# Load and mask entries at the head of the software-pipelined trip order, in a two-layer graph-attention kernel with hand-placed semaphores

A Trainium2 kernel in raw Bass, reviewed for correctness before it was run.

## The reference

~~~python
import numpy as np
import jax
import jax.numpy as jnp
def _softmax(x, axis=-1):
    return jax.nn.softmax(x, axis=axis)
def _gelu(x):
    return jax.nn.gelu(x, approximate=True)
def _silu(x):
    return jax.nn.silu(x)
def _sigmoid(x):
    return jax.nn.sigmoid(x)
def _layernorm(x, axis=-1, eps=1e-05):
    m = jnp.mean(x, axis=axis, keepdims=True)
    v = jnp.var(x, axis=axis, keepdims=True)
    return (x - m) / jnp.sqrt(v + eps)
def _scatter_add(tgt, idx, src, axis=0):
    return tgt.at[idx].add(src)
def _segment_sum(src, seg, n):
    return jax.ops.segment_sum(src, seg, n)
kernel_name = 'mk_adj_seq_d2_adj_r2_57dde2'
def setup_inputs(seed: int=0):
    np.random.seed(seed)
    _w = jnp.asarray
    def _rec_inputs():
        import jax
        import jax.numpy as jnp
        _gk = jax.random.key(seed)
        x = -0.0002928 + 1 * jax.random.normal(jax.random.fold_in(_gk, 1), (128, 128, 256), jnp.float32)
        _w = (1.0 + jnp.arange(128, dtype=jnp.float32)) ** (-0.5)
        _w = _w / _w.mean()
        _pij = jnp.clip(0.125 * _w[:, None] * _w[None, :], 0.0, 1.0)
        _a = jax.random.uniform(jax.random.fold_in(_gk, 2), (128, 128, 128)) < _pij
        adj = _a.astype(jnp.int32)
        return (x, adj)
    x, adj = _rec_inputs()
    def _L0_gnn_setup():
        import jax, jax.numpy as jnp
        import numpy as np
        HIDDEN = 256
        NHEADS = 8
        ALPHA = 0.1
        NUM_HOP = 4
        MASK_VAL = -16384.0
        LN_EPS = 1e-05
        key = jax.random.key(seed)
        ks = jax.random.split(key, 10)
        B, N, H = (8, 512, HIDDEN)
        s = 1.0 / np.sqrt(H)
        x = jax.random.normal(ks[0], (B, N, H), dtype=jnp.float32)
        adj = jax.random.randint(ks[1], (B, N, N), 0, 2, dtype=jnp.int32)
        Wq = jax.random.uniform(ks[2], (H, H), jnp.float32, -s, s)
        bq = jax.random.uniform(ks[3], (H,), jnp.float32, -s, s)
        Wk = jax.random.uniform(ks[4], (H, H), jnp.float32, -s, s)
        bk = jax.random.uniform(ks[5], (H,), jnp.float32, -s, s)
        Wv = jax.random.uniform(ks[6], (H, H), jnp.float32, -s, s)
        bv = jax.random.uniform(ks[7], (H,), jnp.float32, -s, s)
        gamma = jnp.ones((H,), jnp.float32)
        beta = jnp.zeros((H,), jnp.float32)
        return {'x': x, 'adj': adj, 'Wq': Wq, 'bq': bq, 'Wk': Wk, 'bk': bk, 'Wv': Wv, 'bv': bv, 'gamma': gamma, 'beta': beta}
    _L0_gnn_all = _L0_gnn_setup()
    _L0_gnn_in = {k: v for k, v in _L0_gnn_all.items() if k in ('Wq', 'bq', 'Wk', 'bk', 'Wv', 'bv', 'gamma', 'beta')}
    del _L0_gnn_all
    def _L1_gnn_setup():
        import jax, jax.numpy as jnp
        import numpy as np
        B, S, D, H = (2, 1024, 256, 8)
        HD = D // H
        EPS = 1e-05
        def _ln(x, g, b):
            mu = jnp.mean(x, axis=-1, keepdims=True)
            var = jnp.mean((x - mu) ** 2, axis=-1, keepdims=True)
            return (x - mu) * jax.lax.rsqrt(var + EPS) * g + b
        key = jax.random.key(seed)
        ks = jax.random.split(key, 16)
        x = jax.random.normal(ks[0], (B, S, D), dtype=jnp.float32)
        adj = jax.random.randint(ks[1], (B, S, S), 0, 2, dtype=jnp.int32)
        adj = adj.at[:, jnp.arange(S), jnp.arange(S)].set(1)
        edge_attr = jax.random.normal(ks[2], (B, S, S), dtype=jnp.float32)
        sc = 1.0 / np.sqrt(D)
        p = lambda k, shp: jax.random.normal(k, shp, dtype=jnp.float32) * sc
        return {'x': x, 'adj_matrix': adj, 'edge_attr_matrix': edge_attr, 'ln1_g': jnp.ones((D,)), 'ln1_b': jnp.zeros((D,)), 'ln2_g': jnp.ones((D,)), 'ln2_b': jnp.zeros((D,)), 'wq': p(ks[3], (D, D)), 'bq': jnp.zeros((D,)), 'wk': p(ks[4], (D, D)), 'bk': jnp.zeros((D,)), 'wv': p(ks[5], (D, D)), 'bv': jnp.zeros((D,)), 'wo': p(ks[6], (D, D)), 'bo': jnp.zeros((D,)), 'w1': p(ks[7], (D, 4 * D)), 'b1': jnp.zeros((4 * D,)), 'w2': p(ks[8], (4 * D, D)), 'b2': jnp.zeros((D,))}
    _L1_gnn_all = _L1_gnn_setup()
    _L1_gnn_in = {k: v for k, v in _L1_gnn_all.items() if k in ('ln1_g', 'ln1_b', 'ln2_g', 'ln2_b', 'wq', 'bq', 'wk', 'bk', 'wv', 'bv', 'wo', 'bo', 'w1', 'b1', 'w2', 'b2')}
    del _L1_gnn_all
    return {'x': x, 'adj': adj, 'L0_gnn_Wq': _L0_gnn_in['Wq'], 'L0_gnn_bq': _L0_gnn_in['bq'], 'L0_gnn_Wk': _L0_gnn_in['Wk'], 'L0_gnn_bk': _L0_gnn_in['bk'], 'L0_gnn_Wv': _L0_gnn_in['Wv'], 'L0_gnn_bv': _L0_gnn_in['bv'], 'L0_gnn_gamma': _L0_gnn_in['gamma'], 'L0_gnn_beta': _L0_gnn_in['beta'], 'L1_gnn_ln1_g': _L1_gnn_in['ln1_g'], 'L1_gnn_ln1_b': _L1_gnn_in['ln1_b'], 'L1_gnn_ln2_g': _L1_gnn_in['ln2_g'], 'L1_gnn_ln2_b': _L1_gnn_in['ln2_b'], 'L1_gnn_wq': _L1_gnn_in['wq'], 'L1_gnn_bq': _L1_gnn_in['bq'], 'L1_gnn_wk': _L1_gnn_in['wk'], 'L1_gnn_bk': _L1_gnn_in['bk'], 'L1_gnn_wv': _L1_gnn_in['wv'], 'L1_gnn_bv': _L1_gnn_in['bv'], 'L1_gnn_wo': _L1_gnn_in['wo'], 'L1_gnn_bo': _L1_gnn_in['bo'], 'L1_gnn_w1': _L1_gnn_in['w1'], 'L1_gnn_b1': _L1_gnn_in['b1'], 'L1_gnn_w2': _L1_gnn_in['w2'], 'L1_gnn_b2': _L1_gnn_in['b2']}
def reference(x, adj, L0_gnn_Wq, L0_gnn_bq, L0_gnn_Wk, L0_gnn_bk, L0_gnn_Wv, L0_gnn_bv, L0_gnn_gamma, L0_gnn_beta, L1_gnn_ln1_g, L1_gnn_ln1_b, L1_gnn_ln2_g, L1_gnn_ln2_b, L1_gnn_wq, L1_gnn_bq, L1_gnn_wk, L1_gnn_bk, L1_gnn_wv, L1_gnn_bv, L1_gnn_wo, L1_gnn_bo, L1_gnn_w1, L1_gnn_b1, L1_gnn_w2, L1_gnn_b2):
    import jax
    import jax.numpy as jnp
    def _L0_gnn_ref(x, adj, Wq, bq, Wk, bk, Wv, bv, gamma, beta):
        import jax, jax.numpy as jnp
        import numpy as np
        HIDDEN = 256
        NHEADS = 8
        ALPHA = 0.1
        NUM_HOP = 4
        MASK_VAL = -16384.0
        LN_EPS = 1e-05
        B, N, H = x.shape
        u = H // NHEADS
        q = x @ Wq.T + bq
        k = x @ Wk.T + bk
        v = x @ Wv.T + bv
        qh = q.reshape(B, N, NHEADS, u).transpose(0, 2, 1, 3)
        kh = k.reshape(B, N, NHEADS, u).transpose(0, 2, 1, 3)
        vh = v.reshape(B, N, NHEADS, u).transpose(0, 2, 1, 3)
        scores = jnp.einsum('bhnd,bhmd->bhnm', qh, kh)
        mask = (adj == 0)[:, None, :, :]
        scores = jnp.where(mask, MASK_VAL, scores)
        pros = jax.nn.softmax(scores, axis=-1)
        z_init = vh
        z = z_init
        for _ in range(NUM_HOP):
            z = (1.0 - ALPHA) * jnp.einsum('bhnm,bhmd->bhnd', pros, z) + ALPHA * z_init
        h_prime = z.transpose(0, 2, 1, 3).reshape(B, N, H)
        y = x + h_prime
        mu = jnp.mean(y, axis=-1, keepdims=True)
        var = jnp.mean((y - mu) ** 2, axis=-1, keepdims=True)
        return (y - mu) / jnp.sqrt(var + LN_EPS) * gamma + beta
    def _L1_gnn_ref(x, adj_matrix, edge_attr_matrix, ln1_g, ln1_b, ln2_g, ln2_b, wq, bq, wk, bk, wv, bv, wo, bo, w1, b1, w2, b2):
        import jax, jax.numpy as jnp
        import numpy as np
        B, S, D, H = (2, 1024, 256, 8)
        HD = D // H
        EPS = 1e-05
        def _ln(x, g, b):
            mu = jnp.mean(x, axis=-1, keepdims=True)
            var = jnp.mean((x - mu) ** 2, axis=-1, keepdims=True)
            return (x - mu) * jax.lax.rsqrt(var + EPS) * g + b
        b, s, d = x.shape
        residual = x
        nx = _ln(x, ln1_g, ln1_b)
        q = (nx @ wq + bq).reshape(b, s, H, HD).transpose(0, 2, 1, 3)
        k = (nx @ wk + bk).reshape(b, s, H, HD).transpose(0, 2, 1, 3)
        v = (nx @ wv + bv).reshape(b, s, H, HD).transpose(0, 2, 1, 3)
        adjf = adj_matrix.astype(jnp.float32)
        bias = jnp.where(adj_matrix > 0, 0.1 * edge_attr_matrix * adjf, -jnp.inf)[:, None]
        scores = jnp.einsum('bhqd,bhkd->bhqk', q, k) / np.sqrt(HD) + bias
        attn = jax.nn.softmax(scores, axis=-1)
        out = jnp.einsum('bhqk,bhkd->bhqd', attn, v)
        out = out.transpose(0, 2, 1, 3).reshape(b, s, d)
        x1 = residual + (out @ wo + bo)
        n2 = _ln(x1, ln2_g, ln2_b)
        mlp = jax.nn.gelu(n2 @ w1 + b1, approximate=False) @ w2 + b2
        return x1 + mlp
    x = _L0_gnn_ref(x, adj, L0_gnn_Wq, L0_gnn_bq, L0_gnn_Wk, L0_gnn_bk, L0_gnn_Wv, L0_gnn_bv, L0_gnn_gamma, L0_gnn_beta)
    x = _L1_gnn_ref(x, adj, adj, L1_gnn_ln1_g, L1_gnn_ln1_b, L1_gnn_ln2_g, L1_gnn_ln2_b, L1_gnn_wq, L1_gnn_bq, L1_gnn_wk, L1_gnn_bk, L1_gnn_wv, L1_gnn_bv, L1_gnn_wo, L1_gnn_bo, L1_gnn_w1, L1_gnn_b1, L1_gnn_w2, L1_gnn_b2)
    return x
_drawn_inputs = setup_inputs
def setup_inputs(seed=0):
    import zlib
    import numpy as np
    out = dict(_drawn_inputs(seed))
    spreads = {'L0_gnn_gamma': (1.0, 0.2),
     'L0_gnn_beta': (0.0, 0.1),
     'L1_gnn_ln1_g': (1.0, 0.2),
     'L1_gnn_ln1_b': (0.0, 0.1),
     'L1_gnn_ln2_g': (1.0, 0.2),
     'L1_gnn_ln2_b': (0.0, 0.1),
     'L1_gnn_bq': (0.0, 0.267),
     'L1_gnn_bk': (0.0, 0.8),
     'L1_gnn_bv': (0.0, 0.1),
     'L1_gnn_bo': (0.0, 0.1),
     'L1_gnn_b1': (0.0, 0.1),
     'L1_gnn_b2': (0.0, 0.1)}
    factors = {'L0_gnn_bq': 5.774, 'L0_gnn_bk': 8.0}
    for name, (base, spread) in spreads.items():
        noise = np.random.default_rng([zlib.crc32(name.encode()), seed]).standard_normal(out[name].shape)
        drawn = base * np.exp(spread * noise) if base else spread * noise
        out[name] = jnp.asarray(drawn.astype(out[name].dtype))
    for name, factor in factors.items():
        out[name] = (out[name] * factor).astype(out[name].dtype)
    return out
~~~

## The kernel before

This version deadlocked:

~~~text
DeadlockException: Deadlock detected!
simulate(): machine quiescent with 61 timeline(s) still parked — deadlock:
  core 0 I-2372: parked on DeviceAcquire { device: Engine { engine: Activation, component: WAIT_STAGE }, role: OTHER, parts: DeviceParts { mask: 65535, mode: 0 } }
  core 0 I-2372: parked on SemWait { wait: SyncWait { sync_type: semaphore, id: 182, ant_name: Some("s_masked_mA00"), wait_mode: sem_ge_imm, wait_value: Some(1), wait_reg: None }, receive_overhead_ns: 8 }
  core 0 I-2373: parked on DeviceAcquire { device: Engine { engine: Activation, component: WAIT_STAGE }, role: OTHER, parts: DeviceParts { mask: 65535, mode: 0 } }
  core 0 I-2374: parked on DeviceAcquire { device: Engine { engine: Activation, component: WAIT_STAGE }, role: OTHER, parts: DeviceParts { mask: 65535, mode: 0 } }
  core 0 I-2375: parked on DeviceAcquire { device: Engine { engine: Activation, component: WAIT_STAGE }, role: OTHER, parts: DeviceParts { mask: 65535, mode: 0 } }
  core 0 I-2377: parked on DeviceAcquire { device: Engine { engine: Activation, component: WAIT_STAGE }, role: OTHER, parts: DeviceParts { mask: 65535, mode: 0 } }
  core 0 I-2378: parked on DeviceAcquire { device: Engine { engine: Activation, component: WAIT_STAGE }, role: OTHER, parts: DeviceParts { mask: 65535, mode: 0 } }
  core 0 I-2379: parked on DeviceAcquire { device: Engine { engine: Activation, component: ISSUE_QUEUE }, role: OTHER, parts: DeviceParts { mask: 65535, mode: 0 } }
[cut]
~~~

~~~python
from contextlib import ExitStack
import numpy as np
import concourse.bass as bass
from concourse import mybir
ALU = mybir.AluOpType
ACT = mybir.ActivationFunctionType
F32 = mybir.dt.float32
F32R = mybir.dt.float32r
I32 = mybir.dt.int32
P = 128
H = 256
C = H // P
NH = 8
HD = H // NH
HR = P // HD
FF = 4 * H
FC = FF // P
FP = FC // 2
GB = 2
T = GB * P
RING = 4
HOPS = 4
ALPHA = 0.1
KEEP = 1.0 - ALPHA
EPS = 1e-5
MASKED = -1e30
HIGHEST = 3e38
ORDER = """
lt/0 laA/0 lx/0 msA/0 laB/1 msB/1
sA0/1 mA00/1 mA01/1 sA1/1 eA00/1 eA01/1 mA10/1 mA11/1 rA0/1 eA10/1 eA11/1 rA1/1
n1/2 tB/2 qB/2 kB/2 sB0/2 mB00/2 mB01/2 d0/3 eB00/2 eB01/2 sB1/2 mB10/2 mB11/2 rB0/2 pA00/1 pA01/1 vA/1 xv/1
pA10/1 pA11/1 eB10/2 eB11/2 rB1/2 d1/3 st/3
z0/1 vB/2 h0/1 pB00/2 pB01/2 z1/1 pB10/2 pB11/2 h1/1 pv/2 z2/1 xs/0 o/2 h2/1 y2/2 z3/1 n2/2 h3/1 y0/1 tC/2
u0/2 n0/1 u1/2 u2/2 y1/1 u3/2 qA/0 kA/0
"""
KINDS = {"lt": ("load_turned",), "lx": ("load_x",), "xs": ("split_x",),
         "xv": ("shares",), "tB": ("turn", "B"), "tC": ("turn", "C"), "pv": ("attend",), "o": ("output",),
         "y0": ("spread", 0), "y1": ("spread", 1), "y2": ("spread", 2), "n0": ("norm", 0), "n1": ("norm", 1),
         "n2": ("norm", 2), "st": ("store",)}
for _l in "AB":
    for _n in "qk":
        KINDS[f"{_n}{_l}"] = ("project", _n, _l)
    KINDS[f"v{_l}"] = ("values", _l)
    KINDS[f"la{_l}"] = ("load_adj", _l)
    KINDS[f"ms{_l}"] = ("masks", _l)
    for _b in range(GB):
        KINDS[f"s{_l}{_b}"] = ("scores", _l, _b)
        KINDS[f"r{_l}{_b}"] = ("recip", _l, _b)
        for _h in range(2):
            KINDS[f"m{_l}{_b}{_h}"] = ("maxima", _l, _b, _h)
            KINDS[f"e{_l}{_b}{_h}"] = ("exps", _l, _b, _h)
            KINDS[f"p{_l}{_b}{_h}"] = ("turn_probs", _l, _b, _h)
for _k in range(HOPS):
    KINDS[f"z{_k}"] = ("hop", _k)
    KINDS[f"h{_k}"] = ("turn_back", _k)
for _f in range(FP):
    KINDS[f"u{_f}"] = ("up", _f)
for _b in range(GB):
    KINDS[f"d{_b}"] = ("down", _b)
ENTRIES = [(t.split("/")[0], int(t.split("/")[1])) for t in ORDER.split()]
NAMES = [n for n, _ in ENTRIES]
LAG = dict(ENTRIES)
DEPTH = max(LAG.values())
assert sorted(NAMES) == sorted(KINDS)
RINGED = ("turn", "project", "values", "turn_probs", "hop", "turn_back", "attend", "output", "up", "down")
RING_ORDER = [n for n in NAMES if KINDS[n][0] in RINGED]
BANK = {n: i % RING for i, n in enumerate(RING_ORDER)}
SCORE_ORDER = [n for n in NAMES if KINDS[n][0] == "scores"]
UNIT = {(l, b): 2 * "AB".index(l) + b for l in "AB" for b in range(GB)}
class Body:
    def __init__(self, i, pairs=None):
        self.i, self.pairs = i, pairs
        self.names = [n for n in NAMES if self.runs(n)]
        self.counts = {}
    def runs(self, name, back=0):
        return self.pairs is None or 0 <= self.i - back - LAG[name] < self.pairs
    def pair(self, name):
        return self.i - LAG[name]
    def count(self, name, back=0):
        n = 1 - LAG[name] - back
        if n not in self.counts:
            self.counts[n] = self.i + n
        return self.counts[n]
    def before(self, order, name, apart):
        at, back = order.index(name), 0
        while True:
            at -= apart
            while at < 0:
                at, back = at + len(order), back + 1
            if self.pairs is None or self.runs(order[at], back):
                return order[at], back
            if self.i - back < 0:
                return None, 0
def build(nc, x, xT, adj, WqT, bq, WkT, bk, WvT, bv, gamma, beta, ln1_g, ln1_b, ln2_g, ln2_b,
          wq, lbq, wk, lbk, wv, lbv, wo, bo, w1, b1, w2, b2, out):
    G = x.shape[0] // GB
    assert x.shape[1:] == (P, H) and x.shape[0] % GB == 0 and G > DEPTH + 2
    x_v = x.rearrange("(g b) n h -> g n b h", b=GB)
    xT_v = xT.rearrange("g (c p) n -> g p c n", p=P)
    adj_v = adj.rearrange("(g b) n m -> g n b m", b=GB)
    out_v = out.rearrange("(g b) n h -> g n b h", b=GB)
    with ExitStack() as ctx:
        def sb(name, shape, dt=F32):
            return ctx.enter_context(nc.sbuf_tensor(name, shape, dt))
        def sem(name):
            return ctx.enter_context(nc.semaphore(name))
        def parts(name, shape):
            return sb(name + "_high", shape, F32R), sb(name + "_low", shape, F32R)
        wA = {n: parts(f"wA_{n}", [P, C, H]) for n in "qkv"}
        wB = {n: parts(f"wB_{n}", [P, C, H]) for n in "qkv"}
        wo_p = parts("wo", [P, C, H])
        w1_p = parts("w1", [P, C, FF])
        w2_p = parts("w2", [P, FC, H])
        colA = {n: sb(f"colA_{n}", [P, C]) for n in "qk"}
        colB = {n: sb(f"colB_{n}", [P, C]) for n in "qk"}
        b1_col = sb("b1_col", [P, FC])
        g1_col, h1_col = sb("g1_col", [P, C]), sb("h1_col", [P, C])
        g2_col, h2_col = sb("g2_col", [P, C]), sb("h2_col", [P, C])
        bvA_row, bvB_row = sb("bvA_row", [P, H]), sb("bvB_row", [P, H])
        gamma_row, beta_row = sb("gamma_row", [P, H]), sb("beta_row", [P, H])
        bo_row, b2_row = sb("bo_row", [P, H]), sb("b2_row", [P, H])
        ident = sb("ident", [P, P])
        ones = sb("ones", [P, P])
        h1_wide = sb("h1_wide", [P, C, P])
        SPARES = 16
        spare = sb("spare", [P, SPARES])
        tenth, eps, minus_half = sb("tenth", [P, 1]), sb("eps", [P, 1]), sb("minus_half", [P, 1])
        x_sb = sb("x_sb", [P, GB, H])
        xT_sb = sb("xT_sb", [P, C, T])
        adj_sb = {l: sb(f"adj_{l}", [P, GB, P], I32) for l in "AB"}
        mask = {l: sb(f"mask_{l}", [P, GB, P]) for l in "AB"}
        mask_t = sb("mask_t", [P, GB, P])
        inT = {l: parts(f"inT_{l}", [P, C, T]) for l in "ABC"}
        qT = {l: sb(f"qT_{l}", [P, C, T]) for l in "AB"}
        kT = {l: sb(f"kT_{l}", [P, C, T]) for l in "AB"}
        v = {l: sb(f"v_{l}", [P, GB, H]) for l in "AB"}
        xv = sb("xv", [P, GB, H])
        z = sb("z", [P, GB, H])
        y = sb("y", [P, GB, H])
        x1 = sb("x1", [P, GB, H])
        probs = sb("probs", [P, 2 * GB, NH, P])
        negmax = sb("negmax", [P, 2 * GB, NH])
        sums, scaled, rinv = (sb(n, [P, 2 * GB, NH]) for n in ("sums", "scaled", "rinv"))
        probsT = {l: sb(f"probsT_{l}", [P, GB, NH, P]) for l in "AB"}
        zT = sb("zT", [P, GB, C, P])
        oT = parts("oT", [P, GB, C, P])
        x1b = sb("x1b", [P, GB, H])
        nx, n2 = sb("nx", [P, GB, H]), sb("n2", [P, GB, H])
        x2 = sb("x2", [P, GB, H])
        hidden = sb("hidden", [P, 2, 2, T])
        hT = parts("hT", [P, FC, T])
        stats = [sb(f"stats_{n}", [P, GB, 6]) for n in range(3)]
        moments = [sb(f"moments_{n}", [P, GB, 2]) for n in range(3)]
        rstd = [sb(f"rstd_{n}", [P, GB, 1]) for n in range(3)]
        raw = probs[:, :, :, :].rearrange("p a h n -> p (a h n)")
        rawA, rawB = ({n: raw[:, (3 * l + m) * C * H:(3 * l + m + 1) * C * H].rearrange("p (c n) -> p c n", c=C)
                       for m, n in enumerate("qkv")} for l in range(2))
        wo_raw = raw[:, 6 * C * H:7 * C * H].rearrange("p (c n) -> p c n", c=C)
        w1_raw = probsT["A"][:, :, :, :].rearrange("p b h n -> p (b h n)").rearrange("p (c n) -> p c n", c=C)
        w2_raw = probsT["B"][:, :, :, :].rearrange("p b h n -> p (b h n)").rearrange("p (c n) -> p c n", c=FC)
        score_ps = ctx.enter_context(nc.psum_tensor("score_ps", [P, HR, 512], F32))
        ring_ps = ctx.enter_context(nc.psum_tensor("ring_ps", [P, RING, 512], F32))
        s_weights = sem("s_weights")
        s_const0 = sem("s_const0")
        s_const = sem("s_const")
        s_wide = sem("s_wide")
        s_fold = sem("s_fold")
        s_ready = sem("s_ready")
        s_x, s_xT, s_stored = sem("s_x"), sem("s_xT"), sem("s_stored")
        s_adj = {l: sem(f"s_adj_{l}") for l in "AB"}
        s_full = {n: sem(f"s_full_{n}") for n in NAMES if KINDS[n][0] in RINGED + ("scores",)}
        s_out = {n: sem(f"s_out_{n}") for n in RING_ORDER}
        s_high = {n: sem(f"s_high_{n}") for n in NAMES if KINDS[n][0] in ("turn", "attend")}
        s_masked = {n: sem(f"s_masked_{n}") for n in NAMES if KINDS[n][0] == "maxima"}
        s_exp = {n: sem(f"s_exp_{n}") for n in NAMES if KINDS[n][0] == "exps" and KINDS[n][3] == 1}
        s_rinv = {n: sem(f"s_rinv_{n}") for n in NAMES if KINDS[n][0] == "recip"}
        s_scaled = sem("s_scaled")
        s_probs = {n: (sem(f"s_probs_{n}0"), sem(f"s_probs_{n}1")) for n in NAMES if KINDS[n][0] == "recip"}
        s_xhigh, s_split = sem("s_xhigh"), sem("s_split")
        s_maskT = sem("s_maskT")
        s_mask = {l: sem(f"s_mask_{l}") for l in "AB"}
        s_cv, s_xv = sem("s_cv"), sem("s_xv")
        s_stats = [sem(f"s_stats{n}") for n in range(3)]
        s_moments = [sem(f"s_moments{n}") for n in range(3)]
        s_shifted = [sem(f"s_shifted{n}") for n in range(3)]
        s_rstd = [sem(f"s_rstd{n}") for n in range(3)]
        s_yn, s_yg, s_x1, s_nx, s_n2 = sem("s_yn"), sem("s_yg"), sem("s_x1"), sem("s_nx"), sem("s_n2")
        s_x1b, s_x2b = sem("s_x1b"), sem("s_x2b")
        s_h_high = {n: sem(f"s_h_high_{n}") for n in NAMES if KINDS[n][0] == "up"}
        s_h_low = {n: sem(f"s_h_low_{n}") for n in NAMES if KINDS[n][0] == "up"}
        def run(eng, steps):
            for i in range(DEPTH + 1):
                steps(Body(i, G))
            with eng.Fori(DEPTH + 1, G) as i:
                steps(Body(i))
            for i in range(G, G + DEPTH):
                steps(Body(i, G))
        def ring(name):
            return ring_ps[:, BANK[name], :]
        def walk(body, does):
            for name in body.names:
                kind = KINDS[name]
                if kind[0] in does:
                    does[kind[0]](name, *kind[1:])
        block = ctx.enter_context(nc.Block())
        @block.sync
        def _(sp):
            loads = [(rawA["q"], WqT), (rawA["k"], WkT), (rawA["v"], WvT), (rawB["q"], wq), (rawB["k"], wk), (rawB["v"], wv),
                     (wo_raw, wo), (w1_raw, w1), (w2_raw, w2)]
            cols = [(colA["q"], bq), (colA["k"], bk), (colB["q"], lbq), (colB["k"], lbk), (b1_col, b1),
                    (g1_col, ln1_g), (h1_col, ln1_b), (g2_col, ln2_g), (h2_col, ln2_b)]
            rows = [(bvA_row, bv), (bvB_row, lbv), (gamma_row, gamma), (beta_row, beta), (bo_row, bo), (b2_row, b2)]
            for t, w in loads:
                sp.dma_start(t[:, :, :], w.rearrange("(c p) n -> p c n", p=P)).then_inc(s_weights, 16)
            for t, w in cols:
                sp.dma_start(t[:, :], w.rearrange("(c p) -> p c", p=P), allow_slow_non_contiguous=True).then_inc(s_weights, 16)
            for t, w in rows:
                sp.dma_start(t[:, :], w.partition_broadcast(P)).then_inc(s_weights, 16)
            def steps(body):
                def load_turned(name):
                    if body.runs("xs", 1):
                        sp.wait_ge(s_split, body.count("xs", 1))
                    sp.dma_start(xT_sb[:, :, :], xT_v[body.pair(name)]).then_inc(s_xT, 16)
                def load_adj(name, l):
                    back = 1 + LAG[name] - LAG["ms" + l]
                    if body.runs("ms" + l, back):
                        sp.wait_ge(s_mask[l], body.count("ms" + l, back))
                    sp.dma_start(adj_sb[l][:, :, :], adj_v[body.pair(name)]).then_inc(s_adj[l], 16)
                def load_x(name):
                    back = 1 + LAG["lx"] - LAG["xv"]
                    if body.runs("xv", back):
                        sp.wait_ge(s_xv, body.count("xv", back))
                    sp.dma_start(x_sb[:, :, :], x_v[body.pair(name)]).then_inc(s_x, 16)
                def store(name):
                    for b in range(GB):
                        sp.wait_ge(s_out[f"d{b}"], body.pair(name) + 1)
                        sp.dma_start(out_v[body.pair(name)][:, b, :], x2[:, b, :]).then_inc(s_stored, 16)
                walk(body, {"load_turned": load_turned, "load_adj": load_adj, "load_x": load_x, "store": store})
            run(sp, steps)
            sp.wait_ge(s_stored, 16 * GB * G)
        WEIGHTS = 16 * (9 + 9 + 6)
        @block.tensor
        def _(pe):
            pe.wait_ge(s_weights, WEIGHTS)
            pe.wait_ge(s_wide, 1)
            for n, (w, h, m) in enumerate([(rawB["q"], h1_col, c) for c in range(C)] + [(rawB["k"], h1_col, c) for c in range(C)]
                                          + [(w1_raw, h2_col, f) for f in range(FC)]):
                for kc in range(C):
                    last_mm = pe.matmul(ring_ps[:, 0, n:n + 1], w[:, kc, m * P:(m + 1) * P], h[:, kc:kc + 1],
                                        start=(kc == 0), stop=(kc == C - 1))
            for kc in range(C):
                last_mm = pe.matmul(ring_ps[:, 1, 0:H], h1_wide[:, kc, :], rawB["v"][:, kc, :],
                                    start=(kc == 0), stop=(kc == C - 1))
            last_mm.then_inc(s_fold, 1)
            pe.wait_ge(s_ready, 1)
            pe.wait_ge(s_const, 1)
            def steps(body):
                def take(name):
                    old, back = body.before(RING_ORDER, name, RING)
                    if old:
                        pe.wait_ge(s_out[old], body.count(old, back))
                def out_of(name):
                    pe.wait_ge(s_out[name], body.count(name, LAG_BACK[name]))
                def emptied(name, of):
                    pe.wait_ge(s_out[of], body.count(name))
                def by_parts(dst, left, right, chunks):
                    pairs = [(kc, a, b) for kc in range(chunks) for a, b in ((0, 0), (0, 1), (1, 0))]
                    for n, (kc, a, b) in enumerate(pairs):
                        mm = pe.matmul(dst, left(a, kc), right(b, kc), start=(n == 0), stop=(n == len(pairs) - 1))
                    return mm
                def turn(name, l):
                    src, ready = (nx, s_nx) if l == "B" else (n2, s_n2)
                    pe.wait_ge(ready, body.count(name))
                    take(name)
                    for c in range(C):
                        for b in range(GB):
                            at = (c * GB + b) * P
                            mm = pe.transpose(ring(name)[:, at:at + P], src[:, b, c * P:(c + 1) * P], ident[:, :])
                    mm.then_inc(s_full[name], 1)
                def input_ready(name, l):
                    if l == "A":
                        pe.wait_ge(s_split, body.count(name))
                    else:
                        emptied(name, "tB")
                def project(name, n, l):
                    input_ready(name, l)
                    take(name)
                    w = (wA if l == "A" else wB)[n]
                    for c in range(C):
                        mm = by_parts(ring(name)[:, c * T:(c + 1) * T], lambda a, kc: w[a][:, kc, c * P:(c + 1) * P],
                                      lambda a, kc: inT[l][a][:, kc, :], C)
                    mm.then_inc(s_full[name], 1)
                def values(name, l):
                    input_ready(name, l)
                    take(name)
                    w = (wA if l == "A" else wB)["v"]
                    for b in range(GB):
                        mm = by_parts(ring(name)[:, b * H:(b + 1) * H], lambda a, kc: inT[l][a][:, kc, b * P:(b + 1) * P],
                                      lambda a, kc: w[a][:, kc, :], C)
                    mm.then_inc(s_full[name], 1)
                def scores(name, l, b):
                    emptied(name, "q" + l)
                    emptied(name, "k" + l)
                    old, back = body.before(SCORE_ORDER, name, 1)
                    if old:
                        pe.wait_ge(s_masked[f"m{old[1:]}1"], body.count(old, back))
                    for h in range(NH):
                        r, c = h % HR, h // HR
                        mm = pe.matmul(score_ps[:, r, c * P:(c + 1) * P],
                                       qT[l][r * HD:(r + 1) * HD, c, b * P:(b + 1) * P],
                                       kT[l][r * HD:(r + 1) * HD, c, b * P:(b + 1) * P], start=True, stop=True)
                    mm.then_inc(s_full[name], 1)
                def turn_probs(name, l, b, half):
                    pe.wait_ge(s_probs[f"r{l}{b}"][half], body.count(name))
                    take(name)
                    for r in range(HR):
                        mm = pe.transpose(ring(name)[:, r * P:(r + 1) * P], probs[:, UNIT[l, b], half * HR + r, :], ident[:, :])
                    mm.then_inc(s_full[name], 1)
                def mix(name, src, prT):
                    take(name)
                    for b in range(GB):
                        for h in range(NH):
                            r, c = h % HR, h // HR
                            mm = pe.matmul(ring(name)[r * HD:(r + 1) * HD, (b * C + c) * P:(b * C + c + 1) * P],
                                           src[:, b, h * HD:(h + 1) * HD], prT[:, b, h, :], start=True, stop=True)
                    mm.then_inc(s_full[name], 1)
                def hop(name, k):
                    if k:
                        emptied(name, f"h{k - 1}")
                    else:
                        emptied(name, "vA")
                        for half in range(2):
                            for b in range(GB):
                                emptied(name, f"pA{b}{half}")
                    mix(name, z if k else v["A"], probsT["A"])
                def turn_back(name, k):
                    emptied(name, f"z{k}")
                    take(name)
                    for b in range(GB):
                        for c in range(C):
                            at = (b * C + c) * P
                            mm = pe.transpose(ring(name)[:, at:at + P], zT[:, b, c, :], ident[:, :])
                    mm.then_inc(s_full[name], 1)
                def attend(name):
                    emptied(name, "vB")
                    for half in range(2):
                        for b in range(GB):
                            emptied(name, f"pB{b}{half}")
                    mix(name, v["B"], probsT["B"])
                def output(name):
                    emptied(name, "pv")
                    take(name)
                    for b in range(GB):
                        mm = by_parts(ring(name)[:, b * H:(b + 1) * H], lambda a, kc: oT[a][:, b, kc, :],
                                      lambda a, kc: wo_p[a][:, kc, :], C)
                    mm.then_inc(s_full[name], 1)
                def up(name, f):
                    if f == 0:
                        emptied(name, "tC")
                    take(name)
                    for i in range(2):
                        mm = by_parts(ring(name)[:, i * T:(i + 1) * T],
                                      lambda a, kc: w1_p[a][:, kc, (2 * f + i) * P:(2 * f + i + 1) * P],
                                      lambda a, kc: inT["C"][a][:, kc, :], C)
                    mm.then_inc(s_full[name], 1)
                def down(name, b):
                    take(name)
                    pairs = [(f, a, c) for f in range(FC) for a, c in ((0, 0), (0, 1), (1, 0))]
                    for n, (f, a, c) in enumerate(pairs):
                        if b == 0 and n % 6 == 0:
                            pe.wait_ge(s_h_low[f"u{f // 2}"], body.count(name))
                        mm = pe.matmul(ring(name)[:, 0:H], hT[a][:, f, b * P:(b + 1) * P], w2_p[c][:, f, :],
                                       start=(n == 0), stop=(n == len(pairs) - 1))
                    mm.then_inc(s_full[name], 1)
                walk(body, {"turn": turn, "project": project, "values": values, "scores": scores, "turn_probs": turn_probs,
                            "hop": hop, "turn_back": turn_back, "attend": attend, "output": output, "up": up, "down": down})
            run(pe, steps)
        @block.scalar
        def _(act):
            act.wait_ge(s_weights, WEIGHTS)
            act.wait_ge(s_ready, 1)
            def steps(body):
                def full(name):
                    act.wait_ge(s_full[name], body.count(name))
                def turn(name, l):
                    full(name)
                    act.activation(inT[l][0][:, :, :], ring(name).rearrange("p (c n) -> p c n", c=C),
                                   ACT.Copy).then_inc(s_high[name], 1)
                def project(name, n, l):
                    full(name)
                    dst, col = (qT if n == "q" else kT)[l], (colA if l == "A" else colB)[n]
                    scale = HD ** -0.5 if (n, l) == ("q", "B") else 1.0
                    for c in range(C):
                        e = act.activation(dst[:, c, :], ring(name)[:, c * T:(c + 1) * T], ACT.Identity, bias=col[:, c:c + 1],
                                           scale=scale)
                    e.then_inc(s_out[name], 1)
                def exps(name, l, b, half):
                    u = UNIT[l, b]
                    act.wait_ge(s_masked[f"m{l}{b}{half}"], body.count(name))
                    for h in range(half * HR, (half + 1) * HR):
                        e = act.activation(probs[:, u, h, :], probs[:, u, h, :], ACT.Exp, bias=negmax[:, u, h:h + 1],
                                           scale=-1.0, accum_out=sums[:, u, h:h + 1])
                    if half == 1:
                        e.then_inc(s_exp[name], 1)
                def turn_probs(name, l, b, half):
                    if half == 0:
                        full(name)
                        act.activation(probsT[l][:, b, 0:HR, :], ring(name).rearrange("p (h n) -> p h n", h=HR),
                                       ACT.Copy).then_inc(s_out[name], 1)
                def hop(name, k):
                    full(name)
                    act.activation(zT[:, :, :, :], ring(name).rearrange("p (b c n) -> p b c n", b=GB, c=C),
                                   ACT.Copy).then_inc(s_out[name], 1)
                def attend(name):
                    full(name)
                    act.activation(oT[0][:, :, :, :], ring(name).rearrange("p (b c n) -> p b c n", b=GB, c=C),
                                   ACT.Copy).then_inc(s_high[name], 1)
                def up(name, f):
                    full(name)
                    if f >= 2:
                        act.wait_ge(s_h_low[f"u{f - 2}"], body.count(name))
                    for i in range(2):
                        e = act.activation(hidden[:, f % 2, i, :], ring(name)[:, i * T:(i + 1) * T], ACT.Gelu,
                                           bias=b1_col[:, 2 * f + i:2 * f + i + 1])
                    e.then_inc(s_out[name], 1)
                walk(body, {"turn": turn, "project": project, "exps": exps, "turn_probs": turn_probs, "hop": hop,
                            "attend": attend, "up": up})
            run(act, steps)
        @block.vector
        def _(dve):
            dve.wait_ge(s_weights, WEIGHTS)
            dve.wait_ge(s_const, 1)
            for kc in range(C):
                w = dve.tensor_scalar(h1_wide[:, kc, :], ones[:, :], h1_col[:, kc:kc + 1], None, ALU.mult)
            w.then_inc(s_wide, 1)
            dve.wait_ge(s_fold, 1)
            for n, c in (("q", 0), ("k", C)):
                dve.tensor_tensor(colB[n][:, :], ring_ps[:, 0, c:c + C], colB[n][:, :], ALU.add)
            dve.tensor_tensor(b1_col[:, :], ring_ps[:, 0, 2 * C:2 * C + FC], b1_col[:, :], ALU.add)
            dve.tensor_tensor(bvB_row[:, :], ring_ps[:, 1, 0:H], bvB_row[:, :], ALU.add).then_inc(s_wide, 1)
            dve.wait_ge(s_wide, 2)
            dve.tensor_scalar(colB["q"][:, :], colB["q"][:, :], HD ** -0.5, None, ALU.mult)
            for kc in range(C):
                for n in "qkv":
                    dve.tensor_scalar(rawB[n][:, kc, :], rawB[n][:, kc, :], g1_col[:, kc:kc + 1], None, ALU.mult)
                w = dve.tensor_scalar(w1_raw[:, kc, :], w1_raw[:, kc, :], g2_col[:, kc:kc + 1], None, ALU.mult)
            w.then_inc(s_wide, 1)
            dve.wait_ge(s_wide, 3)
            split = ([(rawA[n], wA[n]) for n in "qkv"] + [(rawB[n], wB[n]) for n in "qkv"]
                     + [(wo_raw, wo_p), (w1_raw, w1_p), (w2_raw, w2_p)])
            for raw_w, (w_high, w_low) in split:
                w = dve.tensor_copy(w_high[:, :, :], raw_w[:, :, :])
            w.then_inc(s_wide, 1)
            dve.wait_ge(s_wide, 4)
            for raw_w, (w_high, w_low) in split:
                w = dve.tensor_tensor(w_low[:, :, :], raw_w[:, :, :], w_high[:, :, :], ALU.subtract)
            w.then_inc(s_ready, 1)
            dve.wait_ge(s_ready, 1)
            def steps(body):
                spares = iter(range(SPARES))
                def wait_apart():
                    n = next(spares)
                    dve.memset(spare[:, n:n + 1], 0.0)
                def full(name):
                    dve.wait_ge(s_full[name], body.count(name))
                def masks(name, l):
                    dve.wait_ge(s_adj[l], 16 * (body.pair(name) + 1))
                    if l == "A":
                        dve.tensor_scalar(mask[l][:, :, :], adj_sb[l][:, :, :], 0.0, MASKED, ALU.is_equal, ALU.mult)\
                           .then_inc(s_mask[l], 1)
                    else:
                        dve.tensor_scalar(mask_t[:, :, :], adj_sb[l][:, :, :], 0.0, MASKED, ALU.is_le, ALU.mult)
                        dve.scalar_tensor_tensor(out=mask[l][:, :, :], in0=adj_sb[l][:, :, :], scalar=0.1, in1=adj_sb[l][:, :, :],
                                                 op0=ALU.mult, op1=ALU.mult).then_inc(s_maskT, 1)
                        dve.wait_ge(s_maskT, body.count(name))
                        dve.tensor_tensor(mask[l][:, :, :], mask_t[:, :, :], mask[l][:, :, :], ALU.add).then_inc(s_mask[l], 1)
                def turn(name, l):
                    dve.wait_ge(s_high[name], body.count(name))
                    dve.tensor_tensor(inT[l][1][:, :, :], ring(name).rearrange("p (c n) -> p c n", c=C), inT[l][0][:, :, :],
                                      ALU.subtract).then_inc(s_out[name], 1)
                def values(name, l):
                    full(name)
                    row = bvA_row if l == "A" else bvB_row
                    dve.tensor_tensor(v[l][:, :, :], ring(name).rearrange("p (b n) -> p b n", b=GB),
                                      row[:, :].unsqueeze(1).to_broadcast([P, GB, H]), ALU.add).then_inc(s_out[name], 1)
                def maxima(name, l, b, half):
                    u = UNIT[l, b]
                    if half == 0:
                        dve.wait_ge(s_full[f"s{l}{b}"], body.count(name))
                        dve.wait_ge(s_mask[l], body.count(name))
                    for r in range(HR):
                        h = half * HR + r
                        t = dve.tensor_tensor_reduce(probs[:, u, h, :], score_ps[:, r, half * P:(half + 1) * P],
                                                     mask[l][:, b, :], -1.0, HIGHEST, ALU.add, ALU.min,
                                                     negmax[:, u, h:h + 1])
                    t.then_inc(s_masked[name], 1)
                def recip(name, l, b):
                    u = UNIT[l, b]
                    dve.wait_ge(s_exp[f"e{l}{b}1"], body.count(name))
                    src = sums
                    if l == "B":
                        dve.scalar_tensor_tensor(out=scaled[:, u, :], in0=negmax[:, u, :], scalar=-MASKED / 2,
                                                 in1=sums[:, u, :], op0=ALU.is_lt, op1=ALU.mult).then_inc(s_scaled, 1)
                        dve.wait_ge(s_scaled, GB * body.pair(name) + (b + 1))
                        src = scaled
                    dve.reciprocal(rinv[:, u, :], src[:, u, :]).then_inc(s_rinv[name], 1)
                def turn_probs(name, l, b, half):
                    if half == 1:
                        full(name)
                        dve.tensor_copy(probsT[l][:, b, HR:NH, :], ring(name).rearrange("p (h n) -> p h n", h=HR))\
                           .then_inc(s_out[name], 1)
                def turn_back(name, k):
                    full(name)
                    ps = ring(name).rearrange("p (b n) -> p b n", b=GB)
                    if k < HOPS - 1:
                        dve.scalar_tensor_tensor(out=z[:, :, :], in0=v["A"][:, :, :], scalar=ALPHA / KEEP ** (k + 1), in1=ps,
                                                 op0=ALU.mult, op1=ALU.add).then_inc(s_out[name], 1)
                    else:
                        dve.wait_ge(s_xv, body.count(name))
                        dve.scalar_tensor_tensor(out=y[:, :, :], in0=ps, scalar=KEEP ** HOPS, in1=xv[:, :, :],
                                                 op0=ALU.mult, op1=ALU.add).then_inc(s_out[name], 1)
                def attend(name):
                    dve.wait_ge(s_high[name], body.count(name))
                    dve.tensor_tensor(oT[1][:, :, :, :], ring(name).rearrange("p (b c n) -> p b c n", b=GB, c=C),
                                      oT[0][:, :, :, :], ALU.subtract).then_inc(s_out[name], 1)
                def output(name):
                    full(name)
                    dve.wait_ge(s_x1b, body.count(name))
                    if body.runs("st", 0) and LAG["st"] > LAG[name]:
                        dve.wait_ge(s_stored, 16 * GB * body.pair(name))
                    dve.tensor_tensor(x2[:, :, :], ring(name).rearrange("p (b n) -> p b n", b=GB), x1b[:, :, :],
                                      ALU.add).then_inc(s_out[name], 1)
                def spread(name, n):
                    src = (y, x1, x2)[n]
                    if n == 1:
                        dve.wait_ge(s_x1, body.count(name))
                    else:
                        dve.wait_ge(s_out["h3" if n == 0 else "o"], body.count(name))
                    for b in range(GB):
                        t = dve.bn_stats(stats[n][:, b, :], src[:, b, :])
                    t.then_inc(s_stats[n], 1)
                    dve.wait_ge(s_stats[n], body.count(name))
                    wait_apart()
                    for b in range(GB):
                        t = dve.bn_aggr(moments[n][:, b, :], stats[n][:, b, :])
                    t.then_inc(s_moments[n], 1)
                def norm(name, n):
                    src, dst, signal = ((y, y, s_yn), (x1, nx, s_nx), (x2, n2, s_n2))[n]
                    dve.wait_ge(s_rstd[n], body.count(name))
                    for b in range(GB):
                        t = dve.tensor_scalar(dst[:, b, :], src[:, b, :], moments[n][:, b, 0:1], rstd[n][:, b, :],
                                              ALU.subtract, ALU.mult)
                    t.then_inc(signal, 1)
                def up(name, f):
                    dve.wait_ge(s_out[name], body.count(name))
                    dve.tensor_copy(hT[0][:, 2 * f:2 * f + 2, :], hidden[:, f % 2, :, :]).then_inc(s_h_high[name], 1)
                    dve.wait_ge(s_h_high[name], body.count(name))
                    dve.tensor_tensor(hT[1][:, 2 * f:2 * f + 2, :], hidden[:, f % 2, :, :], hT[0][:, 2 * f:2 * f + 2, :],
                                      ALU.subtract).then_inc(s_h_low[name], 1)
                def down(name, b):
                    full(name)
                    if b == 0:
                        dve.wait_ge(s_x2b, body.count(name))
                    dve.tensor_tensor(x2[:, b, :], ring(name)[:, 0:H], x2[:, b, :], ALU.add).then_inc(s_out[name], 1)
                walk(body, {"masks": masks, "turn": turn, "values": values, "maxima": maxima, "recip": recip,
                            "turn_probs": turn_probs, "turn_back": turn_back, "attend": attend, "output": output,
                            "spread": spread, "norm": norm, "up": up, "down": down})
            run(dve, steps)
        @block.gpsimd
        def _(pool):
            pool.memset(ident[:, :], 0.0)
            pool.memset(ones[:, :], 1.0)
            pool.memset(eps[:, :], EPS)
            pool.memset(minus_half[:, :], -0.5)
            pool.memset(tenth[:, :], ALPHA).then_inc(s_const0, 1)
            pool.wait_ge(s_const0, 1)
            pool.affine_select(out=ident[:, :], in_=ident[:, :], compare_op=ALU.not_equal, fill=1.0, base=0,
                               pattern=[[-1, P]], channel_multiplier=1).then_inc(s_const, 1)
            pool.wait_ge(s_weights, WEIGHTS)
            def steps(body):
                def wide(row):
                    return row[:, :].unsqueeze(1).to_broadcast([P, GB, H])
                def split_x(name):
                    pool.wait_ge(s_xT, 16 * (body.pair(name) + 1))
                    for n in ("qA", "kA", "vA"):
                        if body.runs(n, 1 + LAG["xs"] - LAG[n]):
                            pool.wait_ge(s_full[n], body.count("xs", 1))
                    pool.tensor_copy(inT["A"][0][:, :, :], xT_sb[:, :, :]).then_inc(s_xhigh, 1)
                    pool.wait_ge(s_xhigh, body.count(name))
                    pool.tensor_tensor(inT["A"][1][:, :, :], xT_sb[:, :, :], inT["A"][0][:, :, :],
                                       ALU.subtract).then_inc(s_split, 1)
                def shares(name):
                    pool.wait_ge(s_out["vA"], body.count(name))
                    pool.tensor_tensor(xv[:, :, :], v["A"][:, :, :], tenth[:, :].unsqueeze(1).to_broadcast([P, GB, H]),
                                       ALU.mult).then_inc(s_cv, 1)
                    pool.wait_ge(s_cv, body.count(name))
                    pool.wait_ge(s_x, 16 * (body.pair(name) + 1))
                    pool.tensor_tensor(xv[:, :, :], x_sb[:, :, :], xv[:, :, :], ALU.add).then_inc(s_xv, 1)
                def recip(name, l, b):
                    u = UNIT[l, b]
                    pool.wait_ge(s_rinv[name], body.count(name))
                    for half in range(2):
                        hs = slice(half * HR, (half + 1) * HR)
                        pool.tensor_tensor(probs[:, u, hs, :], probs[:, u, hs, :],
                                           rinv[:, u, hs].unsqueeze(2).to_broadcast([P, HR, P]),
                                           ALU.mult).then_inc(s_probs[name][half], 1)
                def spread(name, n):
                    pool.wait_ge(s_moments[n], body.count(name))
                    pool.tensor_tensor(rstd[n][:, :, :], moments[n][:, :, 1:2], eps[:, :].unsqueeze(1).to_broadcast([P, GB, 1]),
                                       ALU.add).then_inc(s_shifted[n], 1)
                    pool.wait_ge(s_shifted[n], body.count(name))
                    pool.tensor_tensor(rstd[n][:, :, :], rstd[n][:, :, :], minus_half[:, :].unsqueeze(1).to_broadcast([P, GB, 1]),
                                       ALU.pow).then_inc(s_rstd[n], 1)
                def norm(name, n):
                    if n == 0:
                        pool.wait_ge(s_yn, body.count(name))
                        pool.tensor_tensor(x1[:, :, :], y[:, :, :], wide(gamma_row), ALU.mult).then_inc(s_yg, 1)
                        pool.wait_ge(s_yg, body.count(name))
                        pool.tensor_tensor(x1[:, :, :], x1[:, :, :], wide(beta_row), ALU.add).then_inc(s_x1, 1)
                    elif n == 1:
                        pool.tensor_tensor(x1b[:, :, :], x1[:, :, :], wide(bo_row), ALU.add).then_inc(s_x1b, 1)
                    else:
                        pool.wait_ge(s_n2, body.count(name))
                        pool.tensor_tensor(x2[:, :, :], x2[:, :, :], wide(b2_row), ALU.add).then_inc(s_x2b, 1)
                walk(body, {"split_x": split_x, "shares": shares, "recip": recip, "spread": spread, "norm": norm})
            run(pool, steps)
_INS = ["x", "xT", "adj", "L0_gnn_Wq", "L0_gnn_bq", "L0_gnn_Wk", "L0_gnn_bk", "L0_gnn_Wv", "L0_gnn_bv", "L0_gnn_gamma",
        "L0_gnn_beta", "L1_gnn_ln1_g", "L1_gnn_ln1_b", "L1_gnn_ln2_g", "L1_gnn_ln2_b", "L1_gnn_wq", "L1_gnn_bq",
        "L1_gnn_wk", "L1_gnn_bk", "L1_gnn_wv", "L1_gnn_bv", "L1_gnn_wo", "L1_gnn_bo", "L1_gnn_w1", "L1_gnn_b1",
        "L1_gnn_w2", "L1_gnn_b2"]
_TURNED = {"L0_gnn_Wq", "L0_gnn_Wk", "L0_gnn_Wv"}
def kernel(**inputs):
    import numpy as _np
    import concourse.bacc as _bacc
    from concourse import mybir as _mybir
    from concourse.bass_utils import run_bass_kernel_spmd as _run
    nc = _bacc.Bacc("TRN2", target_bir_lowering=False, num_devices=1)
    arrays, args = {}, []
    for name in _INS:
        if name == "xT":
            a = _np.asarray(inputs["x"])
            a = a.reshape(-1, GB * P, H).transpose(0, 2, 1)
        else:
            a = _np.asarray(inputs[name])
        a = _np.ascontiguousarray(a.T if name in _TURNED else a)
        arrays[f"in_{name}_dram"] = a
        args.append(nc.dram_tensor(f"in_{name}_dram", a.shape, _mybir.dt.from_np(a.dtype), kind="ExternalInput").ap())
    shape = tuple(inputs["x"].shape)
    out = nc.dram_tensor("out_0_dram", shape, _mybir.dt.float32, kind="ExternalOutput").ap()
    build(nc, *args, out)
    r = _run(nc, [arrays], core_ids=[0])
    return r.results[0]["out_0_dram"]
~~~

## The change

The kernel runs 64 pairs of graphs through two graph-attention layers as a software pipeline. Each step in `ORDER` carries a lag, and five engine programs walk the same list with their own waits. The change puts both adjacency loads ahead of the load of `x`. It also gives `lx` lag 1, so the sync queue no longer holds back `laB` while it waits for `x_sb` to come free. The `x` load now happens in the same trip as its consumer `xv`.

~~~diff
--- before.py
+++ after.py
@@ -25,9 +25,9 @@
 EPS = 1e-5
 MASKED = -1e30
 HIGHEST = 3e38
 ORDER = """
-lt/0 laA/0 lx/0 msA/0 laB/1 msB/1
+lt/0 laA/0 laB/1 lx/1 msA/0 msB/1
 sA0/1 mA00/1 mA01/1 sA1/1 eA00/1 eA01/1 mA10/1 mA11/1 rA0/1 eA10/1 eA11/1 rA1/1
 n1/2 tB/2 qB/2 kB/2 sB0/2 mB00/2 mB01/2 d0/3 eB00/2 eB01/2 sB1/2 mB10/2 mB11/2 rB0/2 pA00/1 pA01/1 vA/1 xv/1
 pA10/1 pA11/1 eB10/2 eB11/2 rB1/2 d1/3 st/3
 z0/1 vB/2 h0/1 pB00/2 pB01/2 z1/1 pB10/2 pB11/2 h1/1 pv/2 z2/1 xs/0 o/2 h2/1 y2/2 z3/1 n2/2 h3/1 y0/1 tC/2
~~~

## The check

The check is the build for the chip, then a run in the instruction-level simulator with its race detector on. The run must end, and the outputs must be finite and agree with the reference within bounds. The ways it can end:

A. it passes
B. a data race: two accesses to the same memory (SBUF, PSUM or DRAM) that nothing orders, a PSUM bank conflict among them
C. a semaphore race: a wait that different increments can meet, or an increment or clear that is not ordered with a wait and can change what the wait sees
D. deadlock or hang: instructions wait on each other for ever, whether the build finds the cycle, the simulator stops, or the run times out
E. NaN or inf turns up in an output or on the way
F. wrong values: finite, but they differ from the reference by more than the check allows
G. a read of memory that was never written or still holds another tile's data, or an access out of bounds
H. the build refuses the kernel: no space, an operand or instruction that the hardware rules do not allow, or a check of the builder such as low-precision accumulation
I. the chip stops the program with an error

## The review, before the run

**Sync queue (the changed lines).** Before the change, `lx/0` gave `back = 0`, so trip i waited for `s_xv >= i`, which trip i itself produces. `laB` sat behind it, and the vector engine stood in `msB` ahead of `mA00`, which closed the cycle. Now `back = 1 + 1 - 1 = 1` and the wait is `s_xv >= i-1`, met in trip i-1. Trip 1 has no wait, trip 2 waits for 1, and the first loop trip (4) waits for 3 after three increments. `xv` waits for `16 * (pair + 1)` with pair i-1, which matches the new load. `lt`, `laA` and `laB` wait only on trip i-1. `st` waits for `d1` of its own trip, and nothing `d1` needs sits behind it.

**Remaining deadlock.** Walking PE, ACT, DVE and Pool through one trip finds every wait met by an earlier entry or the previous trip. `o` waits for `s_stored >= 32*(i-2)`, exactly what `st` of trip i reaches. In the epilogue, trip 64 still runs `laB` and `lx` for pair 63.

**PSUM.** `RING_ORDER` has 32 entries, a multiple of 4, so banks agree across trips and `take` waits on the last reader. In `turn` and `attend`, DVE reads after ACT through `s_high`. The score banks are refilled only after the second-half maxima. Row tile r always writes bank r.

**Buffer reuse.**
- `probs`, `probsT`, `inT`, `qT`/`kT`, `zT`, `oT`, `hidden`, `hT`, `x1b`, `xv` and `x2` each have a chain from last reader to next writer.
- Weight staging inside `probs` and `probsT` is released by `s_ready`.
- DMA semaphores never have two trips in flight.

**Masks: the least trusted place.** `mask[l]` is one buffer per layer, without rotation. DVE walks `body.names` in `ORDER`, so in trip i it runs `msA/0` first and then `mA00/1`.
- `msA` has pair i. It waits for `16*(i+1)` and overwrites `mask["A"]`.
- `mA00` has pair i-1. Its scores come from `qA/0` and `kA/0` at the end of trip i-1. It adds `mask[l][:, b, :]`, which now holds pair i.

In trip 1, `msA` writes pair 0's mask away with pair 1's, and then `mA00` masks pair 0's scores. Layer B does the same: `msB/1` writes pair i-1 and `mB00/2` consumes pair i-2. Other producers with a smaller lag (`qA/0`, `xs/0`, `y1/1`, `u3/2`) stand after their old consumer in the list. The mask entries stand before it.

The wait does not catch this. `dve.wait_ge(s_mask[l], body.count(name))` asks for i while `msA` has already raised the count to i+1. `wait_ge` accepts being one ahead.

Only pair 63 gets its own mask, because no later mask entry runs. The other 63 pairs attend over another graph's random edges in both layers, which is far outside any tolerance. The mismatch was present before the change, but that run stopped in trip 1.

**Could a race report come first?** The mask write and read are both on DVE. The Trainium skill's page "VectorE: DVE Perf Modes" says that program order alone does not make such a read safe. For A, the `s_maskT` wait in `msB` comes after a later DVE instruction than the mask write, given in-order completion. For B, the chain `s_masked` to ACT to `s_exp` to `rA0` lies between. So the accesses are ordered but belong to the wrong trip.

**Numerics.** The hop scaling `ALPHA / KEEP ** (k + 1)` with the final `KEEP ** HOPS`, the folded LayerNorm gains and the pre-scaled `colB["q"]` agree with the reference. A fully masked layer-B row would give a zero in `scaled` and then inf, as the reference gives NaN. Such rows should be rare in this data.

A 4%, B 4%, C 1%, D 4%, E 2%, F 82%, G 1%, H 1%, I 1%

Forecast: F.

## The result

The version gave wrong values.

~~~text
output 0 (128, 128, 256): relative error 5.093e-01 (under 2e-2 is asked for); farthest at (30, 117, 205): -4.34494161605835 for 1.8132617473602295
~~~

## The repair

A later version passed the same check. Against the failing version:

~~~diff
--- before.py
+++ after.py
@@ -26,7 +26,7 @@
 MASKED = -1e30
 HIGHEST = 3e38
 ORDER = """
-lt/0 laA/0 laB/1 lx/1 msA/0 msB/1
+msA/1 msB/2 lt/0 laA/0 laB/1 lx/1
 sA0/1 mA00/1 mA01/1 sA1/1 eA00/1 eA01/1 mA10/1 mA11/1 rA0/1 eA10/1 eA11/1 rA1/1
 n1/2 tB/2 qB/2 kB/2 sB0/2 mB00/2 mB01/2 d0/3 eB00/2 eB01/2 sB1/2 mB10/2 mB11/2 rB0/2 pA00/1 pA01/1 vA/1 xv/1
 pA10/1 pA11/1 eB10/2 eB11/2 rB1/2 d1/3 st/3
~~~

## Why

**The fault.** The two mask steps run one pair ahead of the steps that use their result, and each layer has only one mask buffer: `mask = {l: sb(f"mask_{l}", [P, GB, P]) for l in "AB"}`. In the failing `ORDER` the lags are `msA/0` against `mA00/1`, and `msB/1` against `mB00/2`. Both mask entries stand before the maxima they feed.

A step works on pair `self.i - LAG[name]`, and the vector engine walks its steps in list order. Count it out for trip i:

- `msA` overwrites `mask["A"]` with the adjacency of pair i.
- `mA00`, `mA01`, `mA10` and `mA11` then add `mask[l][:, b, :]` to the scores of pair i-1.
- `msB` overwrites `mask["B"]` with pair i-1, and the `mB` steps apply it to the scores of pair i-2.

So pair p is masked with the edges of pair p+1 in both layers. Pair 63 escapes, because no later mask step runs after its own.

The semaphore cannot see this. `dve.wait_ge(s_mask[l], body.count(name))` asks for `i + 1 - 1 = i` in `mA00`, while `msA` has already brought the count to i+1 in that trip. A greater-or-equal wait passes when the writer is one pair ahead. The detector reported no race. The accesses are ordered, but in the wrong order for the data.

The printed worst point fits. Graph 30 is pair 15, slot 0. Its layer A maxima run in trip 16, where `msA` has just written pair 16, so graph 32's edges are used. Its layer B maxima run in trip 17, where `msB/1` has again written pair 16. The values stay finite and the relative error is 5.093e-01.

**Where it came from.** The mask lags are the same in the earlier, deadlocked version. That run stopped in trip 1: it was parked on `s_masked_mA00` at `wait_value: Some(1)`, and `eA00/1` asks for `1 + 1 - 1 = 1` there. Reordering the sync queue's loads and giving `lx` lag 1 let the run finish, and the older fault then showed in the values.

**The repair.** The lags `msA/1` and `msB/2` are the cure. Each mask step now handles the same pair as the maxima behind it:

- In trip i `msA` brings `s_mask["A"]` to i, and `mA00` waits for i.
- `msB` brings `s_mask["B"]` to i-1, and `mB00` waits for i-1.

The load guards follow from the lags without further edits. In `load_adj`, `back = 1 + LAG[name] - LAG["ms" + l]` becomes 0. `laA` in trip i therefore waits for `s_mask["A"] >= i`, which that trip's own `msA` supplies, before it overwrites `adj_sb["A"]` with pair i. `msA` itself needs `16 * (body.pair(name) + 1) = 16 * i`, which the load of trip i-1 has supplied. Layer B works the same way with i-1. No cycle arises, because the loads that `msA` and `msB` wait for come from the previous trip.

Moving the two entries to the front of the line does nothing by itself. The entries they pass (`lt`, `laA`, `laB`, `lx`) belong to the sync queue alone, and the vector engine still meets `msA`, `msB`, `mA00` in that order. The order of the loads is also unchanged. Leaving the lags alone and moving the mask entries behind their maxima, past `rA1` and `rB1` whose `s_exp` waits cover the maxima's reads, should also work, as `qA/0` and `kA/0` do behind their consumers; not run.

**Not settled.** The repair changes both lags together, so no run shows how much of the error comes from each layer. No error per graph is printed, so the claim that pair 63 was correctly masked rests on the code.

## On a chip

The fault would do the same harm on a chip: attention over another graph's edges for all pairs but the last, with finite results and no error. This rests on the code, which on one engine puts the overwrite, and then a wait that later vector work must satisfy (`s_maskT` for layer A, `s_exp` by way of the scalar engine for layer B), before the read, and on the Trainium skill's page "TensorE: Matmul & The Clock Gate", which calls the Vector queue strict FIFO. No chip run is shown.

## The review in hindsight

The review named the fault and the right letter. The deciding step was to put pair numbers on producer and consumer in one trip: "`msA` has pair i", "`mA00` has pair i-1", on a buffer "without rotation". It then checked the wait by its value, "asks for i while `msA` has already raised the count to i+1", and did not take the presence of a wait as proof.

Comparing with the other entries also helped. `qA/0`, `xs/0`, `y1/1` and `u3/2` have a smaller lag too, but stand behind the old consumer. The mask entries were the exception.

It also asked whether a race report would come first and found the accesses ordered; the run bore this out. Its account of the sync queue, that the new `lx` wait is met in the previous trip, agrees with a run that ended. No real flaw shows.

## What to carry to other kernels

In a software pipeline with lags, write down for every single-slot buffer which pair the producer and the consumer hold in the same trip. Where both run on one engine and the producer's lag is one smaller, it must stand after the consumer in that engine's order; if the lags are equal, before it. That order does not replace the waits between them. A greater-or-equal wait proves only that the producer has come far enough, not that it has not gone past. When a change clears a deadlock, check the parts that no earlier run reached, since a fault older than the change can sit there.
